# A change to a kernel

A Trainium2 kernel in raw Bass. Each change is traced through the code before it is run; then its result is given, and at the end why.

## The inputs

From the reference program:

~~~python
kernel_name = 'mk_perceiver_d4_seqx_r4_76f787'
~~~

The reference program's inputs, by name, type and shape:

~~~text
x: float32 [1, 128, 256]
ctx_1024: float32 [1, 12544, 256]
mask_BxS2_bf1: bool [1, 12544]
L0_xattn_Wq: float32 [256, 256]
L0_xattn_bq: float32 [256]
L0_xattn_Wk: float32 [256, 256]
L0_xattn_bk: float32 [256]
L0_xattn_Wv: float32 [256, 256]
L0_xattn_bv: float32 [256]
L0_xattn_Wo: float32 [256, 256]
L0_xattn_bo: float32 [256]
L0_attn_W_q: float32 [256, 256]
L0_attn_W_dkv: float32 [256, 64]
L0_attn_W_uk: float32 [64, 256]
L0_attn_W_uv: float32 [64, 256]
L0_attn_W_o: float32 [256, 256]
L0_attn_ln_gamma: float32 [64]
L0_attn_ln_beta: float32 [64]
L0_ffn_w_gate: float32 [768, 256]
L0_ffn_w_up: float32 [768, 256]
L0_ffn_w_down: float32 [256, 768]
L1_xattn_Wq: float32 [256, 256]
L1_xattn_bq: float32 [256]
L1_xattn_Wk: float32 [256, 256]
L1_xattn_bk: float32 [256]
L1_xattn_Wv: float32 [256, 256]
L1_xattn_bv: float32 [256]
L1_xattn_Wo: float32 [256, 256]
L1_xattn_bo: float32 [256]
L1_attn_w_qkv: float32 [256, 3072]
L1_attn_w_out: float32 [1024, 256]
L1_attn_b_out: float32 [256]
L1_attn_ln_gamma: float32 [256]
L1_attn_ln_beta: float32 [256]
L1_ffn_W1: float32 [8, 256, 1024]
L1_ffn_b1: float32 [8, 1024]
L1_ffn_W2: float32 [8, 1024, 256]
L1_ffn_b2: float32 [8, 256]
L1_ffn_Wr: float32 [256, 8]
L1_ffn_br: float32 [8]
L2_xattn_projection: float32 [64, 256]
L2_attn_Wqkv: float32 [16, 256, 48]
L2_attn_bqkv: float32 [16, 48]
L2_attn_Wout: float32 [256, 256]
L2_attn_bout: float32 [256]
L2_ffn_weight: float32 [256, 256]
L2_ffn_bias: float32 [256]
L3_xattn_Wq: float32 [256, 256]
L3_xattn_bq: float32 [256]
L3_xattn_Wk: float32 [256, 256]
L3_xattn_bk: float32 [256]
L3_xattn_Wv: float32 [256, 256]
L3_xattn_bv: float32 [256]
L3_xattn_Wo: float32 [256, 256]
L3_xattn_bo: float32 [256]
L3_xattn_theta: float32 [16]
L3_xattn_gate: float32 [256]
L3_attn_Wq: float32 [256, 256]
L3_attn_bq: float32 [256]
L3_attn_Wk: float32 [256, 256]
L3_attn_bk: float32 [256]
L3_attn_Wv: float32 [256, 256]
L3_attn_bv: float32 [256]
L3_attn_Wo: float32 [256, 256]
L3_attn_bo: float32 [256]
L3_ffn_Wg: float32 [4, 256]
L3_ffn_bg: float32 [4]
L3_ffn_Wi: float32 [1024, 256]
L3_ffn_Wo: float32 [256, 1024]
L3_ffn_A: float32 [4, 4, 256]
L3_ffn_B: float32 [4, 1024, 4]
~~~

## The kernel

This version passes the check below. Parts that the changes do not touch are left out, as marked.

~~~python
from contextlib import ExitStack
import numpy as np
import concourse.bass as bass
from concourse import mybir
ALU = mybir.AluOpType
ACT = mybir.ActivationFunctionType
F32 = mybir.dt.float32
F32R = mybir.dt.float32r
BF16 = mybir.dt.bfloat16
U8 = mybir.dt.uint8
U32 = mybir.dt.uint32
AX_X = mybir.AxisListType.X
P = 128
S = 128
D = 256
DC = D // P
T = 12544
H = 16
DH = D // H
HPB = P // DH
NT = T // P
BANK = 512
LARGEST = 3.0e38
# ... lines 24 to 30 stand in the diff
    "L0_attn": [("W_q", DC * D), ("W_q_swapped", DC * D), ("W_dkv", DC * 64), ("W_uk", D), ("W_uk_swapped", D),
                ("W_uv", D), ("W_o", DC * D), ("ln_gamma", 64), ("ln_beta", 64)],
    "L0_ffn": [("w_gate", 6 * D), ("w_up", 6 * D), ("w_down", 2 * 768)],
    "L1_xattn": XATTN_PACK,
# ... lines 35 to 37 left out
    "L2_attn": [("Wqk", DC * 2 * D), ("Wv", DC * D), ("Wout", DC * D), ("bqk", 4), ("bv", D), ("bout", D)],
    "L2_ffn": [("weight", DC * D), ("bias", D)],
    "L3_xattn": XATTN_PACK + [("Wq_swapped", DC * D), ("bq_swapped", DC)],
    "L3_attn": [("Wq", DC * D), ("Wk", DC * D), ("Wv", DC * D), ("Wo", DC * D), ("bqkv", 3 * DC), ("bo", D)],
    "L3_ffn": [("Wg", DC * 4), ("bg", 4), ("Wi", DC * 1024), ("Wo", 8 * D), ("A", DC * P), ("B", 1024)],
# ... lines 43 to 49 stand in the diff
    at, out = 0, {}
    for name, n in pack:
        out[name] = (at, at + n)
        at += n
    return out, at
IN_PARTS = {"L0_attn": columns(PACKS["L0_attn"])[1], "L0_ffn": columns(PACKS["L0_ffn"])[1],
            "L1_attn": columns(PACKS["L1_attn"])[0]["w_out"][0], "L3_attn": columns(PACKS["L3_attn"])[1]}
ARENA = 2 * columns(XATTN_PACK)[1] + columns(PACKS[QUANTIZED])[1]
def parts(layer):
    return -(-IN_PARTS[layer] // PART) if layer in IN_PARTS else 1
def weights_at(layer):
    if layer == QUANTIZED:
        return columns(XATTN_PACK)[1]
    return ARENA - columns(PACKS[layer])[1] if LAYERS.index(layer) % 2 else 0
def constants():
    p = np.arange(P)
    half = DH // 2
    inv_freq = (np.float32(1.0) / np.float32(10000.0) ** (np.arange(half, dtype=np.float32) / np.float32(half)))
    angle = np.arange(S, dtype=np.float32)[None, :] * inv_freq.astype(np.float32)[(p % DH) % half][:, None]
    sign = np.where(p % DH < half, -1.0, 1.0)[:, None]
    high = 390656.0 * 256
    fill = np.where(p == 0, high, np.where(p == 1, 1e8 - high, 0.0))[:, None] * np.ones((1, P))
    made = {
# ... lines 73 to 77 left out
        "turned": (p % DH < 2)[:, None],
# ... lines 79 to 84 left out
    def after(self, ins):
        self.n += 1
        ins.then_inc(self.sem, 1)
        self.eng.wait_ge(self.sem, self.n)
# ... lines 89 to 102 left out
        self.ps = self.ctx.enter_context(self.nc.psum_tensor(f"{self.name}_ps", [P, 8, BANK], F32))
# ... lines 104 to 109 left out
class Net:
    def __init__(self, nc, ctx, ins):
# ... lines 112 to 120 left out
        self.kv = ctx.enter_context(nc.sbuf_tensor("feature_sums", [64, D + 1], F32))
        self.turn = ctx.enter_context(nc.sbuf_tensor("turn", [P, 24], F32))
        self.arena = ctx.enter_context(nc.sbuf_tensor("weights", [P, ARENA], F32))
# ... lines 124 to 129 left out
    def w(self, layer, name, **split):
        at = weights_at(layer)
        a, b = columns(PACKS[layer])[0][name]
        v = self.arena[:, at + a:at + b]
        return v.rearrange("p (c n) -> p c n", **split) if split else v
# ... lines 135 to 150 left out
    def __init__(self, L, bank=7):
        self.L, self.net, self.bank = L, L.net, bank
# ... lines 153 to 161 left out
        L, x = self.L, self.net.x
# ... lines 163 to 166 left out
        L = self.L
# ... lines 168 to 171 left out
        L = self.L
# ... lines 173 to 178 left out
        L = self.L
# ... lines 180 to 185 left out
        L = self.L
# ... lines 187 to 191 left out
        self.L, self.tag, self.src, self.C, self.dst, self.bank = L, tag, src, C, dst, bank
    def tensor(self, pe, ready, n=1):
        L, C = self.L, self.C
# ... lines 195 to 200 left out
        L, C = self.L, self.C
# ... lines 202 to 209 left out
def project(pe, out, xT, W, cols, start=True, stop=True):
    C = W.shape[1]
    for c in range(C):
        last = pe.matmul(out, xT[:, c, :], W[:, c, cols], start=start and c == 0, stop=stop and c == C - 1)
    return last
# ... lines 215 to 217 left out
        last = pe.matmul(out, W[:, c, cols], xT[:, c, :], start=c == 0, stop=c == C - 1, skip_group_check=True)
    return last
def wide(ap, n):
    return ap.unsqueeze(2).broadcast_to([ap.shape[0], ap.shape[1], n])
def times(ap, m):
    return ap.unsqueeze(1).broadcast_to([ap.shape[0], m, ap.shape[1]])
class SelfAttention:
# ... lines 225 to 227 left out
        self.L, self.dh, self.scale, self.causal, self.units = L, dh, scale, causal, units
# ... lines 229 to 239 left out
        L, per = self.L, P // self.dh
# ... lines 241 to 247 left out
    def scores(self, pe, u):
        L, per, bank = self.L, P // self.dh, u % 2 * 2
# ... lines 250 to 252 left out
        for g in range(2):
            if self.causal:
                pe.matmul(L.ps[:, bank + g, :], L.net.ident_bf[:, :],
                          L.net.causal_bf[:, :, :].rearrange("p a b -> p (a b)"), start=True, stop=False,
                          skip_group_check=True)
# ... lines 258 to 263 left out
        L, dh = self.L, self.dh
# ... lines 265 to 272 left out
        L = self.L
# ... lines 274 to 292 left out
        L = self.L
# ... lines 294 to 305 left out
    def divide(self, dve, u):
        L, dh, width = self.L, self.dh, self.HEADS * self.dh
        dve.wait_ge(L["out_in_psum"], u + 1)
        dve.tensor_tensor(self.out[:, u * width:(u + 1) * width].rearrange("p (h n) -> p h n", n=dh),
                          L.ps[:, u % 2 * 2, 0:width].rearrange("p (h n) -> p h n", n=dh),
                          wide(self.den[:, u % 2, 1, :], dh), ALU.mult).then_inc(L["attended"], 1)
    def vector(self, dve, qT):
        L, o = self.L, self.L.order(dve, "attention_dve")
# ... lines 314 to 335 left out
class TransposedSelfAttention(SelfAttention):
    BANK_FREED = "centred"
    def output(self, pe, u):
        L, dh = self.L, self.dh
# ... lines 340 to 346 left out
        L = self.L
# ... lines 348 to 367 left out
        L = self.L
# ... lines 369 to 386 left out
    def vector(self, dve, qT):
        L, o = self.L, self.L.order(dve, "attention_dve")
        for u in range(self.units + 1):
            if u < self.units:
# ... lines 391 to 394 left out
                dve.tensor_tensor(self.p[:, u % 2, :, :], self.scores_psum(u), wide(self.mx[:, u % 2, :], S),
# ... lines 396 to 398 left out
            if u:
# ... lines 400 to 404 left out
                dve.tensor_tensor(p, p, wide(den[:, 1, :], S), ALU.mult).then_inc(L["p_divided"], 1)
KEYS = 2 * P
NCHUNK = T // KEYS
BLOCK = 4
LAG = BLOCK + 2
BLOCKS = -(-NCHUNK // BLOCK)
STEPS = NCHUNK + LAG + 1
# ... lines 412 to 424 stand in the diff
        free = E_BANKS if step < NCHUNK else E_BANKS + (KV_BANK,) if step < NCHUNK + 2 else TAIL_BANKS
        b = min(free, key=lambda i: (used.get(i, -1), free.index(i)))
        before.append(used.get(b, -1))
        used[b] = at[key] = len(at)
        bank.append(b)
# ... lines 430 to 441 stand in the diff
class CrossAttention:
    PIECES = 9
    PIECE_OPS = 7
    def __init__(self, L, causal=False, masked=False, turned=False, dequantizing=False):
        self.L, self.net, self.nc, self.dequantizing = L, L.net, L.nc, dequantizing
        self.causal, self.masked, self.turned = causal, masked, turned
        self.first = L.name == LAYERS[0]
# ... lines 449 to 457 left out
        self.v_ring = sb("v_ring", [P, V_RING, 2, H, DH + 1])
# ... lines 459 to 473 left out
        self.sums = chunk[0].rearrange("p (i n) -> p i n", n=S)
        self.o = chunk[1][:, 0:D]
        self.oT = chunk[2][:, 0:DC * S].rearrange("p (c n) -> p c n", n=S)
        self.rden = sb("rden", [S, H])
# ... lines 478 to 488 left out
    def w(self, name, **split):
        return self.net.w(self.L.name, name, **split)
# ... lines 491 to 493 left out
        L = self.L
# ... lines 495 to 498 left out
    def pack_keys(self, sp, m, quarter):
        L, s = self.L, m % 3
        if quarter == 0:
            sp.wait_ge(L["k_lo_ready"], m + 1)
            sp.wait_ge(L["tails_filled"], 80)
        if m >= 3:
            sp.wait_ge(L["e_filled"], E_AT["scores", m - 3, 4 + quarter] + 1)
        own = slice(32 * quarter, 32 * quarter + 32)
        sp.dma_start(self.k_packed[s][0:32, quarter, :, :].rearrange("p d t -> p (d t)").bitcast(F32),
                     self.k_ring[own, m % K_RING, 0, :, :].rearrange("p d t -> p (d t)").bitcast(F32))\
          .then_inc(L[f"packed{s}_{quarter}"], 16)
        sp.dma_start(self.k_packed[s][32:96, quarter, :, :].rearrange("p d t -> p (d t)").bitcast(F32),
                     self.k_ring[own, m % K_RING, :, :, :].rearrange("p a d t -> p a (d t)").bitcast(F32))\
          .then_inc(L[f"packed{s}_{quarter}"], 16)
    def load_key_mask(self, act, m):
        L, s = self.L, m % 3
# ... lines 515 to 517 left out
    def load_mask(self, act, n):
        L, s = self.L, n % 2
        if n >= 2:
            act.wait_ge(L["fill_ready"], n - 1)
        act.dma_start(self.mask_chunk[s][:, :],
                      self.mask_dram[0:1, n * KEYS:(n + 1) * KEYS].broadcast_to([P, KEYS]))\
           .then_inc(L[f"mask_loaded{s}"], 16)
    def load_shift(self, sp, b):
        L = self.L
        sp.wait_ge(L["e_drained"], E_AT["turned", b] + 1)
        sp.dma_start(self.q_packed[b % 2][96:98, :, :].bitcast(F32), self.stage_T[32:64, :].bitcast(F32))\
          .then_inc(L["shift_loaded"], 16)
    def fill_tails(self, sp):
        L, tail = self.L, slice(96, P)
# ... lines 532 to 539 left out
    def pack_queries(self, sp, quarter):
        L = self.L
# ... lines 542 to 549 left out
        sp.dma_start(heads(packed[32:96, :, :]), self.q_pairs[own, :, :, :]
                     .rearrange("r a (c h) n -> r a c (h n)", c=DC)[:, :, :, 2 * quarter * S:(2 * quarter + 2) * S])\
          .then_inc(L["q_packed_ready"], 16)
    def fill_queries(self, sp):
        L = self.L
        if self.masked:
# ... lines 556 to 560 left out
    def repeat_queries(self, sp):
        L = self.L
        sp.wait_ge(L["q_packed_ready"], 16 * (9 if self.masked else 8))
        sp.dma_start(self.q_packed[1][0:96, :, :].bitcast(F32), self.q_packed[0][0:96, :, :].bitcast(F32))\
# ... lines 565 to 571 stand in the diff
            i -= parts(name)
    def sync(self, sp):
        L, ins = self.L, self.net.ins
        if self.masked:
# ... lines 576 to 578 left out
        if self.masked:
# ... lines 580 to 582 left out
                  .then_inc(L["mask_stored"], 16)
            for r in range(4):
                sp.dma_start(self.fill_terms[32 * r:32 * r + 2, :].bitcast(F32), self.net.const("fill")[0:2, :])\
# ... lines 586 to 610 stand in the diff
        L, xnT = self.L, self.norm.xnT
        pe.wait_ge(L["xnT_ready"], 1)
        for c in range(DC):
            last = project_T(pe, L.ps[:, 0, c * S:(c + 1) * S], xnT, self.w("Wq", c=DC), slice(c * P, (c + 1) * P))
        if self.turned:
            for c in range(DC):
# ... lines 617 to 630 stand in the diff
            if n > V_APART:
                pe.wait_ge(L["v_drained"], n)
        if part == 2:
            if 1 <= n < V_APART:
# ... lines 635 to 641 stand in the diff
                last = pe.matmul(L.ps[:, KV_BANK, d * KEYS:(d + 1) * KEYS], wk[:, b, e, d * P:(d + 1) * P],
                                 x[:, a, e, :], start=start, stop=stop, skip_group_check=True)
            else:
# ... lines 645 to 651 stand in the diff
        if not 0 <= n < NCHUNK:
            return
        L, batch, slot, bank = self.L, 2 * n + d, n % K_RING, self.L.ps[:, M_BANK:M_BANK + 4, :]
        cornered = self.causal and n == NCHUNK - 1
        pe.wait_ge(L["q_heads_ready"], d + 1)
        if d == 0:
            pe.wait_ge(L["k_hi_ready"], n + 1)
            if self.masked:
                pe.wait_ge(L["fill_ready"], n + 1)
        for strips in ((0, 1), (2, 3)) if step < LAG else ((0, 1, 2, 3),):
            if batch:
                pe.wait_ge(L["batch_reduced"], 2 * (batch - 1) + strips[-1] // 2 + 1)
            if self.masked:
                for r in strips:
                    own = slice(32 * r, 32 * r + 2)
                    pe.matmul(bank[:, r, :], self.fill_terms[own, :], times(self.fill_rows[n % 2][own, :], 2), start=True,
                              stop=False, tile_position=(32 * r, 0), skip_group_check=True)
# ... lines 669 to 683 left out
    def pe_bank_free(self, pe, unit):
        L, bank = self.L, E_BANK[unit]
        if E_BEFORE[unit] >= 0:
            pe.wait_ge(L["e_drained"], E_BEFORE[unit] + 1)
        elif bank == KV_BANK:
            pe.wait_ge(L["v_drained"], NCHUNK)
        elif bank in E_BANKS:
            pe.wait_ge(L["v_drained"], V_APART)
        else:
            pe.wait_ge(L["batch_reduced"], 4 * NCHUNK)
    def pe_unit(self, pe, m, u):
        if not 0 <= m < NCHUNK:
            return
        L, s, half, quarter = self.L, m % 3, u // 4, u % 4
        unit = E_AT["scores", m, u]
        bank = E_BANK[unit]
        q = self.q_packed[m // BLOCK % 2]
        if u == 0 and m % BLOCK == 0:
            pe.wait_ge(L["shift_loaded"], 16 * (m // BLOCK + 1))
        if u == 0 and m == BLOCK:
            pe.wait_ge(L["q_repeated"], 32 if self.masked else 16)
        if half == 0:
            pe.wait_ge(L[f"packed{s}_{quarter}"], 32 * (m // 3 + 1))
        if u == 0 and self.masked:
            pe.wait_ge(L[f"key_mask_loaded{s}"], 16 * (m // 3 + 1))
        self.pe_bank_free(pe, unit)
        cornered = self.causal and m == NCHUNK - 1 and half == 1
        if cornered:
            pe.matmul(L.ps[:, bank, :], self.net.ident_bf[:, :],
                      self.net.causal_T_bf[:, :, :].rearrange("p a b -> p (a b)"), start=True, stop=False,
                      skip_group_check=True)
        for d in range(DC):
            pair = quarter + 4 * d
            last = pe.matmul(L.ps[:, bank, d * 2 * S:(d + 1) * 2 * S],
                             self.k_packed[s][:, quarter, d, half * P:(half + 1) * P],
                             q[:, 2 * pair:2 * pair + 2, :].rearrange("p h n -> p (h n)"), start=not cornered,
                             stop=True, skip_group_check=True)
        last.then_inc(L["e_filled"], 1)
    def pe_turned(self, pe, b):
        L, unit = self.L, E_AT["turned", b]
        pe.wait_ge(L["stage_ready"], b + 1)
        self.pe_bank_free(pe, unit)
        pe.transpose(L.ps[0:64, E_BANK[unit], 0:S], self.stage[:, :], self.net.const("identity"))\
          .then_inc(L["e_filled"], 1)
    def pe_factor(self, pe, b):
        L, unit = self.L, E_AT["factor", b]
# ... lines 730 to 739 left out
        L, t = self.L, 2 * m + half
# ... lines 741 to 749 left out
    def tensor(self, pe):
        L = self.L
# ... lines 752 to 755 left out
        pe.matmul(L.ps[:, ACC_BANK, :], self.net.zeros_bf[:, 0:P], self.net.zeros_bf[:, :], start=True, stop=True,
                  skip_group_check=True)
        if self.masked:
            pe.wait_ge(L["fill_terms_loaded"], 64)
        for step in range(STEPS):
            m = step - LAG
            b = block_turned(step)
            if m == 0:
                pe.wait_ge(L["q_packed_ready"], 16 * (9 if self.masked else 8))
                pe.wait_ge(L["v_ones_ready"], 1)
            if step < LAG - 1:
                self.pe_batch(pe, step, 0)
                self.pe_project(pe, step, 0)
                self.pe_project(pe, step, 1)
                self.pe_batch(pe, step, 1)
                self.pe_project(pe, step, 2)
                self.pe_project(pe, step, 3)
            elif step == LAG - 1:
                self.pe_project(pe, step, 0)
                self.pe_project(pe, step, 1)
                if self.first:
                    pe.wait_ge(L["constants_made"], 4)
                self.pe_turned(pe, b)
                self.pe_batch(pe, step, 0)
                self.pe_project(pe, step, 2)
# ... lines 781 to 788 stand in the diff
                self.pe_batch(pe, step, 0)
                self.pe_attend(pe, m - 1, 0)
                self.pe_attend(pe, m - 1, 1)
# ... lines 792 to 799 stand in the diff
                    self.pe_factor(pe, b)
                self.pe_unit(pe, m, 6)
                self.pe_batch(pe, step, 1)
                self.pe_unit(pe, m, 7)
            else:
                self.pe_unit(pe, m, 0)
                self.pe_unit(pe, m, 1)
# ... lines 807 to 834 stand in the diff
        L, t, quarter = self.L, 2 * m + u // 4, u % 4
        unit = E_AT["scores", m, u]
        if quarter == 0 and t >= P_RING:
            act.wait_ge(L["tile_attended"], t - P_RING + 1)
        act.wait_ge(L["e_filled"], unit + 1)
        act.activation(self.p[t % P_RING][:, 4 * quarter:4 * quarter + 4, :],
                       L.ps[:, E_BANK[unit], :].rearrange("p (h n) -> p h n", n=S), ACT.Exp)\
           .then_inc(L["e_drained"], 1)
    def act_drain_k(self, act, n):
        if n >= NCHUNK or self.masked:
            return
        L = self.L
# ... lines 847 to 849 left out
        for d in range(DC):
            last = act.activation(self.k_full[n % 2][:, d, :], L.ps[:, KV_BANK, d * KEYS:(d + 1) * KEYS],
                                  ACT.Identity, bias=self.w("bk")[:, d:d + 1])
        last.then_inc(L["k_full_ready"], 1)
    def act_drain_v(self, act, n):
        if n >= NCHUNK:
            return
        L = self.L
        act.wait_ge(L["v_in_psum"], n + 1)
        if n >= V_RING:
            act.wait_ge(L["tile_attended"], 2 * (n - V_RING) + 2)
        act.activation(self.v_ring[:, n % V_RING, :, :, 0:DH].rearrange("p t h n -> p (t h) n"),
                       L.ps[:, self.v_bank(n), :].rearrange("p (m n) -> p m n", n=DH), ACT.Copy)\
           .then_inc(L["v_drained"], 1)
    def act_turned(self, act, b):
        L, unit = self.L, E_AT["turned", b]
        act.wait_ge(L["e_filled"], unit + 1)
        if b:
            act.wait_ge(L["shift_loaded"], 16 * b)
        act.activation(self.stage_T[:, :], L.ps[0:64, E_BANK[unit], 0:S], ACT.Copy).then_inc(L["e_drained"], 1)
    def act_factor(self, act, b):
        L, unit = self.L, E_AT["factor", b]
        act.wait_ge(L["e_filled"], unit + 1)
        if b >= 2:
            act.wait_ge(L["rescaled"], b - 1)
        act.activation(self.factor[:, :], L.ps[:, E_BANK[unit], :], ACT.Exp).then_inc(L["e_drained"], 1)
# ... lines 876 to 879 left out
        L, net = self.L, self.net
# ... lines 881 to 888 left out
        L = self.L
# ... lines 890 to 897 left out
        L, c = self.L, n % 3
# ... lines 899 to 904 left out
        L = self.L
# ... lines 906 to 911 left out
        L = self.L
        act.wait_ge(L["q_heads_ready"], DC)
        act.activation(self.q_pairs[:, 1, :, :], self.q_hi[:, :, :].bitcast(F32), ACT.Copy).then_inc(L["q_copied"], 1)
    def scalar(self, act):
        L = self.L
# ... lines 917 to 925 left out
        if self.masked:
            act.wait_ge(L["mask_stored"], 32)
            self.load_mask(act, 0)
            self.load_mask(act, 1)
        for step in range(STEPS):
            m = step - LAG
            b = block_turned(step)
            if self.masked and step == LAG - 1:
                self.load_key_mask(act, 0)
            self.act_unit(act, m, 0)
            if self.masked and 0 < m + 1 < NCHUNK:
                self.load_key_mask(act, m + 1)
# ... lines 938 to 955 stand in the diff
            if step == DC:
                self.act_copy_queries(act)
        self.attended.scalar(act)
    def gpsimd(self, pool):
        L, ones = self.L, self.net.const("ones")
        self.wait_first(pool)
        self.norm.gpsimd(pool)
        def split_context(n):
            if n >= NCHUNK:
# ... lines 965 to 967 left out
            if n >= ROUNDED_APART:
                pool.wait_ge(L[f"ctx_loaded{c}"], 16 * (n // 3 + 1))
                pool.wait_ge(L["v_in_psum"], n - 2)
                pool.tensor_tensor(hi, self.ctx_chunk[c][:, :, :], wide(ones[:, 0:DC], KEYS), ALU.mult)\
# ... lines 972 to 975 left out
        def split_keys(n):
# ... lines 977 to 982 left out
            if old >= 0:
                for quarter in range(4):
                    pool.wait_ge(L[f"packed{old % 3}_{quarter}"], 32 * (old // 3 + 1))
                pool.wait_ge(L["batch_scored"], 4 * (old + 1))
            pool.tensor_tensor(hi, k[:, :, :], wide(ones[:, 0:DC], KEYS), ALU.mult).then_inc(L["k_hi_ready"], 1)
# ... lines 988 to 994 left out
        for step in range(NCHUNK):
# ... lines 996 to 1004 left out
    def dequantize(self, dve, o, i):
# ... lines 1006 to 1008 left out
        L = self.L
# ... lines 1010 to 1012 left out
        if op == 0:
            dve.wait_ge(self.net.loaded[LAYERS.index(QUANTIZED)], 16 * parts(QUANTIZED))
# ... lines 1015 to 1028 left out
        L, tn = self.L, self.net.turn
        for c in range(DC):
            dve.tensor_scalar(self.qT[:, c, :], L.ps[:, 0, c * S:(c + 1) * S], self.w("bq")[:, c:c + 1],
                              tn[:, 22 + c:23 + c], ALU.add, ALU.mult)
# ... lines 1033 to 1041 left out
        L, batch = self.L, 2 * n + d
# ... lines 1043 to 1047 left out
    def update_shift(self, dve, o, b):
        L, stage, first = self.L, self.stage, b % 2
        most = self.maxima[:, (BLOCK + 1) * (1 - first), :]
        one, two = stage[:, 32:48].bitcast(F32R), stage[:, 48:64].bitcast(F32R)
        dve.wait_ge(L["batch_reduced"], 4 * min(BLOCK * (b + 1), NCHUNK))
# ... lines 1053 to 1058 left out
        last = dve.tensor_tensor(self.shift[:, b % 2, :], stage[:, 32:48], stage[:, 48:64], ALU.add)
# ... lines 1060 to 1068 left out
        L, acc = self.L, self.L.ps[:, ACC_BANK, :]
# ... lines 1070 to 1075 left out
        L = self.L
# ... lines 1077 to 1088 left out
    def vector(self, dve):
        L, net = self.L, self.net
# ... lines 1091 to 1114 left out
                last = dve.tensor_scalar(self.qT[:, c, :], L.ps[:, 0, c * S:(c + 1) * S], self.w("bq")[:, c:c + 1],
                                         DH ** -0.5, ALU.add, ALU.mult)
            o.after(last)
        o.after(dve.tensor_copy(self.qT_halves[:, 0, :, :].bitcast(F32R), self.qT[:, :, :]))
        for c in range(DC):
            dve.tensor_tensor(self.q_hi[:, c * HPB:(c + 1) * HPB, :], times(self.qT_halves[:, 0, c, :], HPB),
                              wide(net.const("head16"), S), ALU.mult).then_inc(L["q_heads_ready"], 1)
# ... lines 1122 to 1126 left out
        for step in range(STEPS):
# ... lines 1128 to 1132 left out
            if step >= LAG - 1:
                self.reduce_batch(dve, step, 0)
            if step >= BLOCK + LAG and (step - LAG) % BLOCK == 0:
                self.rescale(dve, (step - LAG) // BLOCK)
            if self.dequantizing and step >= DEQUANTIZED_FROM:
                for i in range(2):
                    self.dequantize(dve, o, 2 * (step - DEQUANTIZED_FROM) + i)
            self.reduce_batch(dve, step, 1)
            if b is not None:
                self.update_shift(dve, o, b)
        if self.first:
            dve.wait_ge(net.second_part_loaded, 16)
        dve.wait_ge(L["tile_attended"], NT)
        dve.tensor_copy(self.sums[:, :, :], L.ps[:, ACC_BANK, :].rearrange("p (i n) -> p i n", i=4))\
           .then_inc(L["sums_ready"], 1)
# ... lines 1148 to 1156 stand in the diff
class TurnedWeights:
    SHAPES = (("w_gate", 6), ("w_up", 6), ("w_down", 2))
    def __init__(self, L):
        self.L, self.net = L, L.net
    def tensor(self, pe, n, banks):
        name, row_blocks = self.SHAPES[n]
        w = self.net.w(QUANTIZED, name, c=row_blocks)
# ... lines 1164 to 1168 left out
    def scalar(self, act, n, banks):
        w = self.net.w(QUANTIZED, self.SHAPES[n][0])
# ... lines 1171 to 1174 left out
class LatentAttention:
# ... lines 1176 to 1178 left out
        self.L, self.net, self.norm = L, L.net, NormRows(L)
# ... lines 1180 to 1187 left out
        self.oT = sb("oT", [P, DC, S])
        self.att = SelfAttention(L, DH, DH ** -0.5, True, 2, self.kT, self.v, self.o)
        self.attended = Transposed(L, "oT", self.o, DC, self.oT, 5)
    def w(self, name, **split):
        return self.net.w(self.L.name, name, **split)
    def sync(self, sp):
        self.net.load_weights(sp, LAYERS.index(self.L.name) + 1)
    def tensor(self, pe):
        L, xnT, n = self.L, self.norm.xnT, self.RANK
# ... lines 1197 to 1200 left out
        project(pe, L.ps[:, 0, 0:n], xnT, self.w("W_dkv", c=DC), slice(0, n)).then_inc(L["lat_in_psum"], 1)
# ... lines 1202 to 1224 left out
        project(pe, L.ps[:, 6, 0:D], self.oT, self.w("W_o", c=DC), slice(0, D)).then_inc(L["y_in_psum"], 1)
    def scalar(self, act):
        L = self.L
# ... lines 1228 to 1238 left out
        L, st = self.L, self.lat_stats
# ... lines 1240 to 1246 left out
        ps, net = self.L.ps, self.net
# ... lines 1248 to 1252 left out
    def vector(self, dve):
        L, net, st = self.L, self.net, self.lat_stats
# ... lines 1255 to 1273 left out
        dve.wait_ge(L["y_in_psum"], 1)
        o.after(dve.tensor_tensor(net.x[:, :], net.x[:, :], L.ps[:, 6, 0:D], ALU.add))
class CausalAttention:
    def __init__(self, L):
        self.L, self.net, self.norm = L, L.net, NormRows(L)
# ... lines 1279 to 1281 left out
        self.oT = sb("oT", [P, DC, S])
        self.att = SelfAttention(L, DH, DH ** -0.5, True, 2, self.kT, self.v, self.o)
        self.attended = Transposed(L, "oT", self.o, DC, self.oT, 5)
    def w(self, name, **split):
        return self.net.w(self.L.name, name, **split)
# ... lines 1287 to 1290 left out
    def tensor(self, pe):
        L, xnT = self.L, self.norm.xnT
# ... lines 1293 to 1295 left out
        for part in range(2):
# ... lines 1297 to 1301 left out
        project(pe, L.ps[:, 6, 0:D], xnT, self.w("Wv", c=DC), slice(0, D)).then_inc(L["v_in_psum"], 1)
# ... lines 1303 to 1307 left out
        project(pe, L.ps[:, 6, 0:D], self.oT, self.w("Wout", c=DC), slice(0, D)).then_inc(L["y_in_psum"], 1)
    def scalar(self, act):
        L = self.L
# ... lines 1311 to 1318 left out
    def vector(self, dve):
        L, net = self.L, self.net
# ... lines 1321 to 1330 left out
        dve.tensor_tensor(self.v[:, :], L.ps[:, 6, 0:D], self.w("bv"), ALU.add).then_inc(L["v_ready"], 1)
        self.att.vector(dve, self.qT)
        dve.wait_ge(L["y_in_psum"], 1)
        o.after(dve.tensor_tensor(net.x[:, :], net.x[:, :], L.ps[:, 6, 0:D], ALU.add))
        o.after(dve.tensor_tensor(net.x[:, :], net.x[:, :], self.w("bout"), ALU.add))
class FeatureSums:
    M = 64
# ... lines 1338 to 1342 left out
        self.L, self.net = L, L.net
        self.first, self.count = self.SHARES[L.name]
        ring = min(self.RING, self.count)
# ... lines 1346 to 1356 left out
        L, n, c = self.L, self.TILES, i % self.RING
# ... lines 1358 to 1370 left out
    def start(self, pe):
        pe.matmul(self.L.ps[:, 7, :], self.net.zeros_bf[:, 0:P], self.net.zeros_bf[:, :], start=True, stop=True,
                  skip_group_check=True)
    def logits(self, pe, i):
        L, M, c = self.L, self.M, i % self.RING
# ... lines 1376 to 1386 left out
        L = self.L
# ... lines 1388 to 1392 left out
    def sums(self, pe, i):
        L, M, c = self.L, self.M, i % self.RING
# ... lines 1395 to 1402 left out
    def add(self, dve):
        L, kv, part = self.L, self.net.kv[:, :], self.L.ps[0:self.M, 7, 0:D + 1]
        dve.wait_ge(L["chunk_summed"], self.count)
        if self.first:
            dve.tensor_tensor(kv, kv, part, ALU.add).then_inc(L["kv_ready"], 1)
        else:
            dve.tensor_copy(kv, part).then_inc(L["kv_ready"], 1)
        dve.wait_ge(L["kv_ready"], 1)
class WideAttention:
# ... lines 1412 to 1415 left out
        self.L, self.net, self.norm = L, L.net, NormRows(L, bank=4)
# ... lines 1417 to 1420 left out
        self.oT = sb("oT", [P, IC, S])
# ... lines 1422 to 1424 left out
    def w(self, name, **split):
        return self.net.w(self.L.name, name, **split)
# ... lines 1427 to 1437 left out
        L, st = self.L, self.y_stats
# ... lines 1439 to 1445 left out
    def tensor(self, pe):
        L, xnT, IC = self.L, self.norm.xnT, self.IC
# ... lines 1448 to 1457 left out
        for b in range(2):
            at = 2 * self.INNER + b * BANK
            project(pe, L.ps[:, 4 + b, :], xnT, qkv, slice(at, at + BANK)).then_inc(L["v_in_psum"], 1)
# ... lines 1461 to 1466 left out
        project(pe, L.ps[:, 0, 0:D], self.oT, self.w("w_out", c=IC), slice(0, D)).then_inc(L["y_in_psum"], 1)
    def scalar(self, act):
        L = self.L
# ... lines 1470 to 1479 left out
    def vector(self, dve):
        L, net, st = self.L, self.net, self.y_stats
# ... lines 1482 to 1495 left out
        dve.wait_ge(L["y_in_psum"], 1)
# ... lines 1497 to 1504 left out
class AbsoluteMaximum:
    def __init__(self, L, scales, bank):
        self.L, self.scales, self.bank = L, scales, bank
    def tensor(self, pe, k):
        L = self.L
        pe.wait_ge(L["row_absmax_ready"], k + 1)
        pe.matmul(L.ps[:, self.bank, 0:P], self.scales[:, k, 0:1].broadcast_to([P, P]), L.net.const("identity"),
                  start=True, stop=True, skip_group_check=True).then_inc(L["absmax_in_psum"], 1)
    def vector(self, dve, o, k, src):
        L, sc = self.L, self.scales
# ... lines 1515 to 1518 left out
class QuantizedGatedLayer:
    I = 768
    IC = I // P
    def __init__(self, L):
        self.L, self.net, self.norm = L, L.net, NormRows(L)
        sb, I = L.sb, self.I
# ... lines 1525 to 1530 left out
        self.oT = sb("oT", [P, self.IC, S])
# ... lines 1532 to 1542 left out
    def tensor(self, pe):
        L, f = self.L, self.features
# ... lines 1545 to 1565 left out
        project(pe, L.ps[:, 0, 0:D], self.oT, self.turned["w_down"], slice(0, D)).then_inc(L["y_in_psum"], 1)
    def scalar(self, act):
        L, f = self.L, self.features
# ... lines 1569 to 1577 left out
        L = self.L
# ... lines 1579 to 1581 left out
        L, sc = self.L, self.scales
# ... lines 1583 to 1588 left out
    def vector(self, dve):
        L, net, I = self.L, self.net, self.I
# ... lines 1591 to 1608 left out
        dve.wait_ge(L["y_in_psum"], 1)
# ... lines 1610 to 1613 left out
class ExpertLayer:
# ... lines 1615 to 1617 left out
        self.L, self.net, self.norm = L, L.net, NormRows(L)
# ... lines 1619 to 1626 left out
        L, E, ins = self.L, self.E, self.net.ins
# ... lines 1628 to 1635 left out
    def tensor(self, pe):
        L, xnT, E = self.L, self.norm.xnT, self.E
# ... lines 1638 to 1640 left out
        project(pe, L.ps[:, 6, 0:E], xnT, self.net.w(L.name, "Wr", c=DC), slice(0, E)).then_inc(L["logits_in_psum"], 1)
# ... lines 1642 to 1669 left out
        L, E = self.L, self.E
# ... lines 1671 to 1686 left out
        L, net, E, r = self.L, self.net, self.E, self.route
# ... lines 1688 to 1711 left out
        self.L, self.net, self.turn = L, L.net, L.net.turn
# ... lines 1713 to 1717 left out
        L, tn = self.L, self.turn
# ... lines 1719 to 1724 left out
        L, tn = self.L, self.turn
# ... lines 1726 to 1732 left out
        for k, quarter in ((0, 0.0), (2, 0.25)):
# ... lines 1734 to 1745 left out
        L, tn, net = self.L, self.turn, self.net
# ... lines 1747 to 1756 left out
class FeatureAttention:
    M = FeatureSums.M
    def __init__(self, L):
        self.L, self.net, self.norm = L, L.net, NormRows(L, bank=4)
# ... lines 1761 to 1774 left out
    def tensor(self, pe):
        L, M, f = self.L, self.M, self.features
# ... lines 1777 to 1793 left out
        pe.matmul(L.ps[:, 5, 0:D + 1], self.rf_q[:, :], self.net.kv[:, :], start=True, stop=True)\
          .then_inc(L["y_in_psum"], 1)
    def scalar(self, act):
        L, M, f = self.L, self.M, self.features
# ... lines 1798 to 1808 left out
    def vector(self, dve):
        L, net = self.L, self.net
# ... lines 1811 to 1815 left out
        dve.wait_ge(L["y_in_psum"], 1)
# ... lines 1817 to 1820 left out
class Float8Layer:
    MOST = 448.0
    def __init__(self, L):
        self.L, self.net, self.norm = L, L.net, NormRows(L)
# ... lines 1825 to 1836 left out
        L = self.L
# ... lines 1838 to 1840 left out
    def tensor(self, pe):
        L = self.L
# ... lines 1843 to 1847 left out
        project(pe, L.ps[:, 0, 0:D], xq, self.wq[:, :].rearrange("p (c n) -> p c n", c=DC), slice(0, D))\
            .then_inc(L["y_in_psum"], 1)
    def quantize(self, dve, o, k, out, src):
        L, sc, n = self.L, self.scales, src.shape[1]
# ... lines 1852 to 1863 left out
    def vector(self, dve):
# ... lines 1865 to 1873 left out
        dve.wait_ge(L["y_in_psum"], 1)
# ... lines 1875 to 1878 left out
class LinearAttention:
# ... lines 1880 to 1890 left out
    def tensor(self, pe):
# ... lines 1892 to 1901 left out
        project(pe, L.ps[:, 3, 0:D], self.qkvT[:, 0, :, :], self.net.w(L.name, "Wo", c=DC), slice(0, D))\
            .then_inc(L["y_in_psum"], 1)
# ... lines 1904 to 1910 left out
    def vector(self, dve):
# ... lines 1912 to 1937 left out
        dve.wait_ge(L["y_in_psum"], 1)
        dve.tensor_tensor(self.y[:, :], L.ps[:, 3, 0:D], net.w(L.name, "bo"), ALU.add).then_inc(L["y_ready"], 1)
        dve.wait_ge(L["gelu_ready"], 1)
        o.after(dve.tensor_tensor(net.x[:, :], net.x[:, :], self.y[:, :], ALU.add))
class AdaptedExpertLayer:
# ... lines 1943 to 1957 left out
    def w(self, name, **split):
        return self.net.w(self.L.name, name, **split)
# ... lines 1960 to 1970 left out
    def tensor(self, pe):
# ... lines 1972 to 1975 left out
        project(pe, L.ps[:, 6, 0:E], xnT, self.w("Wg", c=DC), slice(0, E)).then_inc(L["logits_in_psum"], 1)
        project_T(pe, L.ps[:, 7, 0:S], xnT, self.w("A", c=DC), slice(0, P)).then_inc(L["low_in_psum"], 1)
# ... lines 1978 to 1992 left out
        project(pe, L.ps[:, 6, 0:D], self.hT, self.w("Wo", c=self.HC), slice(0, D)).then_inc(L["y_in_psum"], 1)
# ... lines 1994 to 2011 left out
    def vector(self, dve):
# ... lines 2013 to 2043 left out
        dve.wait_ge(L["y_in_psum"], 1)
# ... lines 2045 to 2089 left out
def cols(v):
    return v.reshape(-1, P).T
def each(v):
    return np.broadcast_to(v.reshape(1, -1), (P, v.size))
def padded(a):
    return np.concatenate([a, np.zeros((P - a.shape[0], a.shape[1]), a.dtype)])
def swapped_halves(w, half):
    order = np.arange(DH)
    order[:half], order[half:2 * half] = np.arange(half, 2 * half), np.arange(half)
    return w.reshape(w.shape[0], H, DH)[:, :, order].reshape(w.shape[0], D)
def packed(g):
# ... lines 2101 to 2107 stand in the diff
        return got
    a = lambda k: g(f"L0_attn_{k}")
    qkv = g("L2_attn_Wqkv").transpose(1, 0, 2)
# ... lines 2111 to 2116 left out
    return {
        "L0_xattn": xattn("L0_xattn", False),
        "L0_attn": {"W_q": rows(a("W_q")), "W_q_swapped": rows(swapped_halves(a("W_q"), 8)),
                    "W_dkv": rows(a("W_dkv")), "W_uk": padded(a("W_uk")),
                    "W_uk_swapped": padded(swapped_halves(a("W_uk"), 8)), "W_uv": padded(a("W_uv")),
                    "W_o": rows(a("W_o")), "ln_gamma": each(a("ln_gamma")), "ln_beta": each(a("ln_beta"))},
# ... lines 2123 to 2142 left out
    def g(name):
        return np.asarray(inputs[name])
# ... lines 2145 to 2172 left out
~~~

## The check

Each version is built for the chip and then run in the instruction-level simulator with its race detector on. The run must end, and the outputs must be finite and agree with the reference within bounds. A version can fail by a data race, a semaphore race, a deadlock, NaN or inf, wrong values, a read of memory that it has not written, or a refusal by the build. The simulator fills memory that was never written with NaN and refuses most reads of bytes that still belong to an earlier tile. The race detector takes semaphore waits and drains, with what follows from them, as order. Queue order serves between TensorE's matmuls and transposes, except in the row-tile case below; on another engine it does not order a compute instruction's write after an earlier compute instruction's read, whatever the distance. It also counts as data races, when nothing orders them, two engines on one PSUM bank and 32-partition quadrant, reads included; two matmuls from different row tiles of one tiling mode into one bank and quadrant; and two Pool instructions in which different Q7 cores both read or both write the same 16 partitions, the cores being counted from each operand's start partition. A wait on an engine's compute instruction covers its earlier compute instructions. Most reads of SBUF or PSUM bytes last written under another tensor's name are refused, padding included.

## Change 1, to the kernel above

~~~diff
--- before.py
+++ after.py
@@ -24,7 +24,7 @@
 NEG = -1.0e30
 ROUND = 12582912.0
 XATTN_PACK = [("Wq", DC * D), ("Wk", DC * D), ("bq", DC), ("bk", DC), ("Wv", DC * D), ("Wo", DC * D),
-              ("bv", D), ("bo", D)]
+              ("bv", DC), ("bo", D)]
 FIRST_PART = 2 * DC * D + 2 * DC
 PACKS = {
     "L0_xattn": XATTN_PACK,
@@ -43,7 +43,7 @@
 }
 LAYERS = list(PACKS)
 QUANTIZED = "L0_ffn"
-PART = 512
+PART = 1024
 CONSTS = [("identity", P), ("ones", P), ("causal", P), ("causal_T", P), ("rope_cos", S), ("rope_sin", S),
           ("head16", 8), ("head32", 4), ("neg_half", 1), ("fill", P), ("turned", 1), ("turn_sign", 1)]
 def columns(pack):
@@ -412,13 +412,17 @@
 K_RING, V_RING, P_RING = LAG + 1, LAG + 2, 3
 V_APART = LAG - 1
 ROUNDED_APART = LAG
-DEQUANTIZED_FROM = 18
+DEQUANTIZED_FROM = 17
 E_BANKS, M_BANK, KV_BANK, ACC_BANK = (0, 1), 2, 6, 7
 TAIL_BANKS = E_BANKS + (KV_BANK,) + tuple(range(M_BANK, M_BANK + 4))
 def turn_step(b):
     return min(BLOCK * b + LAG - 1, NCHUNK + 2)
 def block_turned(step):
     return next((b for b in range(BLOCKS) if turn_step(b) == step), None)
+def turned_before(step):
+    return 3 if step < NCHUNK else 5
+def factor_before(step):
+    return 6 if step < NCHUNK else 8
 def e_order():
     at, bank, before, used = {}, [], [], {}
     def unit(key, step):
@@ -430,12 +434,12 @@
     for step in range(STEPS):
         m = step - LAG
         b = block_turned(step)
-        for u in range(8):
-            if u == 3 and b is not None:
+        for u in range(9):
+            if u == turned_before(step) and b is not None:
                 unit(("turned", b), step)
-            if u == 6 and b:
+            if u == factor_before(step) and b:
                 unit(("factor", b), step)
-            if 0 <= m < NCHUNK:
+            if u < 8 and 0 <= m < NCHUNK:
                 unit(("scores", m, u), step)
     return at, bank, before
 E_AT, E_BANK, E_BEFORE = e_order()
@@ -565,7 +569,7 @@
           .then_inc(L["q_repeated"], 16)
     def weight_parts(self, sp, step):
         ahead = ["L0_attn", QUANTIZED] if self.dequantizing else [LAYERS[LAYERS.index(self.L.name) + 1]]
-        i = step - 4
+        i = step - 8
         for name in ahead:
             if 0 <= i < parts(name):
                 self.net.load_weights_part(sp, name, i)
@@ -586,25 +590,31 @@
                   .then_inc(L["fill_terms_loaded"], 16)
         for step in range(STEPS):
             m, b = step - LAG + 2, block_turned(step)
-            if step + 3 < NCHUNK and step < LAG:
+            if step + 3 < NCHUNK and step < LAG + 2:
                 self.load_context(sp, step + 3)
             if step == 0:
                 self.fill_tails(sp)
             if step == 1:
                 self.fill_queries(sp)
+            if 1 <= step < 3:
                 for quarter in range(4):
-                    self.pack_keys(sp, 0, quarter)
+                    self.pack_keys(sp, step - 1, quarter)
             if 3 <= step < 5:
                 self.pack_queries(sp, 2 * step - 6)
                 self.pack_queries(sp, 2 * step - 5)
-            if 0 < m < NCHUNK:
+            if b == 0:
+                self.load_shift(sp, 0)
+            if step == LAG - 1:
+                for quarter in range(4):
+                    self.pack_keys(sp, 2, quarter)
+            if step == LAG:
+                self.repeat_queries(sp)
+            if 2 < m < NCHUNK:
                 for quarter in range(4):
                     self.pack_keys(sp, m, quarter)
-            if b is not None:
+            if b:
                 self.load_shift(sp, b)
-            if step == LAG:
-                self.repeat_queries(sp)
-            if step + 3 < NCHUNK and step >= LAG:
+            if step + 3 < NCHUNK and step >= LAG + 2:
                 self.load_context(sp, step + 3)
             self.weight_parts(sp, step)
     def pe_queries(self, pe):
@@ -617,14 +627,14 @@
                 last = project_T(pe, L.ps[:, M_BANK, c * S:(c + 1) * S], xnT, self.w("Wq_swapped", c=DC),
                                  slice(c * P, (c + 1) * P))
         last.then_inc(L["q_in_psum"], 1)
-    def pe_project(self, pe, n, part):
+    def pe_project(self, pe, n, part, first=0, end=6):
         if n >= NCHUNK:
             return
         L, x, (wk, wv) = self.L, self.ctx_halves[n % 3], self.w_halves
         terms = [(a, b, e) for a, b in ((0, 0), (0, 1), (1, 0)) for e in range(DC)]
         if n == 0:
             pe.wait_ge(L["wk_ready" if part < 2 else "wv_ready"], 1)
-        if part == 0:
+        if part == 0 and first == 0:
             pe.wait_ge(L["ctx_split"], n + 1)
             if 1 <= n <= V_APART:
                 pe.wait_ge(L["k_full_ready"], n)
@@ -635,7 +645,7 @@
                 pe.wait_ge(L["v_drained"], n)
             if n >= V_APART:
                 pe.wait_ge(L["k_full_ready"], n + 1)
-        for a, b, e in terms:
+        for a, b, e in terms[first:end]:
             start, stop = (a, b, e) == terms[0], (a, b, e) == terms[-1]
             if part < 2:
                 d = part
@@ -645,7 +655,7 @@
                 t = part - 2
                 last = pe.matmul(L.ps[:, self.v_bank(n), t * D:(t + 1) * D], x[:, a, e, t * P:(t + 1) * P], wv[:, b, e, :],
                                  start=start, stop=stop, skip_group_check=True)
-        if part % 2:
+        if part % 2 and end == 6:
             last.then_inc(L["k_in_psum" if part == 1 else "v_in_psum"], 1)
     def pe_batch(self, pe, step, d):
         n = step - 1
@@ -781,8 +791,9 @@
                 self.pe_project(pe, step, 3)
                 self.pe_batch(pe, step, 1)
             elif step < NCHUNK:
-                self.pe_project(pe, step, 0)
+                self.pe_project(pe, step, 0, 0, 4)
                 self.pe_unit(pe, m, 0)
+                self.pe_project(pe, step, 0, 4, 6)
                 self.pe_project(pe, step, 1)
                 self.pe_unit(pe, m, 1)
                 self.pe_unit(pe, m, 2)
@@ -792,8 +803,8 @@
                 if b is not None:
                     self.pe_turned(pe, b)
                 self.pe_unit(pe, m, 3)
+                self.pe_unit(pe, m, 4)
                 self.pe_project(pe, step, 2)
-                self.pe_unit(pe, m, 4)
                 self.pe_unit(pe, m, 5)
                 self.pe_project(pe, step, 3)
                 if b:
@@ -807,28 +818,34 @@
                 self.pe_unit(pe, m, 2)
                 if step == NCHUNK:
                     self.pe_attend(pe, m - 1, 0)
-                if b is not None:
-                    self.pe_turned(pe, b)
                 self.pe_unit(pe, m, 3)
                 self.pe_batch(pe, step, 0)
                 self.pe_attend(pe, m - 1, 1)
                 self.pe_unit(pe, m, 4)
+                if b is not None:
+                    self.pe_turned(pe, b)
                 self.pe_unit(pe, m, 5)
+                self.pe_unit(pe, m, 6)
+                self.pe_unit(pe, m, 7)
                 if b:
                     self.pe_factor(pe, b)
-                self.pe_unit(pe, m, 6)
-                self.pe_unit(pe, m, 7)
                 self.pe_attend(pe, m, 0)
                 self.pe_batch(pe, step, 1)
         if self.first:
             pe.wait_ge(self.net.second_part_loaded, 16)
+        for c in range(DC):
+            pe.matmul(L.ps[:, 2, 0:D], self.w("bv")[:, c:c + 1].broadcast_to([P, S]), self.w("Wo", c=DC)[:, c, :],
+                      start=c == 0, stop=False, skip_group_check=True)
         pe.wait_ge(L["sums_ready"], 1)
         for i in range(4):
             last = pe.transpose(L.ps[:, 0, i * S:(i + 1) * S], self.sums[:, i, :], self.net.const("identity"))
         last.then_inc(L["sums_in_psum"], 1)
         self.attended.tensor(pe, L["o_ready"])
         self.attended.wait(pe)
-        project(pe, L.ps[:, 2, 0:D], self.oT, self.w("Wo", c=DC), slice(0, D)).then_inc(L["y_in_psum"], 1)
+        for c in range(DC):
+            last = pe.matmul(L.ps[:, 2, 0:D], self.oT[:, c, :], self.w("Wo", c=DC)[:, c, :], start=False, stop=c == DC - 1,
+                             skip_group_check=True)
+        last.then_inc(L["y_in_psum"], 1)
     def act_unit(self, act, m, u):
         if not 0 <= m < NCHUNK:
             return
@@ -938,18 +955,17 @@
             self.act_unit(act, m, 1)
             self.act_drain_k(act, step)
             self.act_unit(act, m, 2)
-            if b is not None:
-                self.act_turned(act, b)
-            self.act_unit(act, m, 3)
-            if self.masked and 2 <= step + 2 < NCHUNK:
-                self.load_mask(act, step + 2)
-            self.act_unit(act, m, 4)
-            self.act_unit(act, m, 5)
-            self.act_drain_v(act, step)
-            if b:
-                self.act_factor(act, b)
-            self.act_unit(act, m, 6)
-            self.act_unit(act, m, 7)
+            for u in range(3, 9):
+                if u == turned_before(step) and b is not None:
+                    self.act_turned(act, b)
+                if u == factor_before(step) and b:
+                    self.act_factor(act, b)
+                if u < 8:
+                    self.act_unit(act, m, u)
+                if self.masked and u == 3 and 2 <= step + 2 < NCHUNK:
+                    self.load_mask(act, step + 2)
+                if u == 5:
+                    self.act_drain_v(act, step)
             self.act_round_context(act, step + 3)
             if step < DC:
                 self.act_low_queries(act, step)
@@ -1148,9 +1164,8 @@
         dve.wait_ge(L["sums_in_psum"], 1)
         sums = L.ps[:, 0, :].rearrange("p (h n) -> p h n", n=32)
         o.after(dve.reciprocal(self.rden[:, :], sums[:, :, DH]))
-        o.after(dve.tensor_tensor(self.o[:, :].rearrange("p (h n) -> p h n", n=DH), sums[:, :, 0:DH],
-                                  wide(self.rden[:, :], DH), ALU.mult))
-        dve.tensor_tensor(self.o[:, :], self.o[:, :], self.w("bv"), ALU.add).then_inc(L["o_ready"], 1)
+        dve.tensor_tensor(self.o[:, :].rearrange("p (h n) -> p h n", n=DH), sums[:, :, 0:DH], wide(self.rden[:, :], DH),
+                          ALU.mult).then_inc(L["o_ready"], 1)
         o.after(dve.tensor_tensor(net.x[:, :], net.x[:, :], self.w("bo"), ALU.add))
         dve.wait_ge(L["y_in_psum"], 1)
         o.after(dve.tensor_tensor(net.x[:, :], net.x[:, :], L.ps[:, 2, 0:D], ALU.add))
@@ -2101,7 +2116,7 @@
     def xattn(n, turn):
         w = (lambda a: a) if n == "L0_xattn" else (lambda a: a.T)
         got = {k: rows(w(g(f"{n}_{k}"))) for k in ("Wq", "Wk", "Wv", "Wo")}
-        got |= {"bq": cols(g(f"{n}_bq")), "bk": cols(g(f"{n}_bk")), "bv": each(g(f"{n}_bv")), "bo": each(g(f"{n}_bo"))}
+        got |= {"bq": cols(g(f"{n}_bq")), "bk": cols(g(f"{n}_bk")), "bv": cols(g(f"{n}_bv")), "bo": each(g(f"{n}_bo"))}
         if turn:
             got |= {"Wq_swapped": rows(swapped_halves(w(g(f"{n}_Wq")), 1)),
                     "bq_swapped": cols(swapped_halves(g(f"{n}_bq")[None, :], 1)[0])}
~~~

### Trace

1. The diff, in order.
- `XATTN_PACK`: "bv" goes from D to DC columns. This moves "bo" and alters `ARENA` and `weights_at`.
- `PART` goes from 512 to 1024. This alters `parts()` and the semaphore targets `16 * parts`.
- `DEQUANTIZED_FROM` goes from 18 to 17.
- `turned_before` and `factor_before` reorder `e_order` in steps from NCHUNK on.
- `weight_parts` uses `i = step - 8`.
- SP `sync`: pack_keys 1 and 2, load_shift(0), repeat_queries and load_context move.
- `pe_project` takes a term range, and part 0 is split around unit 0 in KV_BANK.
- PE middle steps: unit 4 goes ahead of part 2.
- PE tail: the turned and factor units go later.
- PE end: bv @ Wo is accumulated into bank 2 before `sums_ready`, then oT @ Wo is added to it.
- ACT: the loop `range(3, 9)`.
- DVE: the add of bv is gone, and `o_ready` sits on the divide.
- Host: bv is packed with `cols`.

2. Unit order. NCHUNK = 12544/256 = 49, LAG = 6, STEPS = 56, BLOCKS = 13. turn_step(11) = 49 and turn_step(12) = 51, so both fall in the tail. For those steps `e_order` puts turned before unit 5 and factor after unit 7. PE issues 4, turned, 5, 6, 7, factor. ACT drains turned at u = 5 and factor at u = 8. In middle steps turned precedes unit 3 and factor precedes unit 6 on all three sides. `act_drain_v` still follows unit 5. The `e_filled` and `e_drained` counts agree.

3. Are the shifts still in time? Turned(11) comes at step 49, and unit (44, 0) at step 50 waits for `shift_loaded` 192. Turned(12) comes at step 51, and its first user m = 48 is at step 54. SP issues load_shift(12) after pack_keys(47), which waits for scores (44, 7) of step 50. There is no cycle.

4. The split projection. `pe_project(step, 0, 0, 4)` issues terms 0 to 3 with start on term 0. Unit 0 then writes bank 0 or 1, and terms 4 and 5 finish in bank 6. Bits in bank 6 are not cleared by a start in another bank, since the Trainium skill's PSUM page limits the zero region to the output's own bank. `first == 0` keeps the part 0 waits single. The increment still follows part 1 with `end == 6`. This closes.

5. SP order. pack_keys(1) at step 2 waits for `k_lo_ready` 2; contexts 3, 4 and 5 are already issued by then. load_shift(0) at step 5 needs PE's turned(0), which needs batches up to chunk 3, and none of these needs SP's pack(2). pack(2) then follows, `repeat_queries` comes at step 6, and pack(3) at step 7 (`m = step - 4`) waits for scores (0, 4..7) of PE step 6. Packs 0, 1, 2, 3, … each occur once, so 32 per slot use holds. load_context(10) moves ahead of pack(3); PE steps 6, 7 and 8 have packs 0, 1 and 2 already. No cycle appears in the printed lines.

6. The bias matmul. `self.w("bv")[:, c:c+1].broadcast_to([P, S])` is a stationary operand with free step 0, the form that `AbsoluteMaximum.tensor` also uses. With `cols`, partition p of column c holds bv[c*128+p], matching row p of Wo chunk c, so the product is bv @ Wo on every row. start is set on c = 0 only, and the later oT products have start=False. Is bank 2 still being read by ACT at that point? The preceding `pe_attend` of the last tile has to follow the Exp of unit (48, 7), but its waits are left out. Weights past FIRST_PART are covered by `second_part_loaded`, waited for just above when `self.first`.

7. Arena layout, summed in columns. Old XATTN_PACK: 4*512 + 2 + 2 + 256 + 256 = 2564. New: 2048 + 2 + 2 + 2 + 256 = 2310. L0_ffn: 6*256 + 6*256 + 2*768 = 4608. L0_attn: 512 + 512 + 128 + 256 + 256 + 256 + 512 + 64 + 64 = 2560.
Old ARENA = 2*2564 + 4608 = 9736. L0_ffn lay at 2564 to 7172, and L0_attn at 9736 - 2560 = 7176 to 9736. Four columns were free between them.
New ARENA = 2*2310 + 4608 = 9228. L0_ffn, by `return columns(XATTN_PACK)[1]`, lies at 2310 to 6918. L0_attn, index 1 and therefore odd, lies at 9228 - 2560 = 6668 to 9228. Columns 6668 to 6918 now belong to both: the last 250 of w_down and the first 250 of W_q.

8. Are the two ever live together? `ahead = ["L0_attn", QUANTIZED] if self.dequantizing` loads both during the same layer. L0_attn has ceil(2560/1024) = 3 parts, at steps 8, 9 and 10. L0_ffn has 5, at steps 11 to 15. With 1024-column parts, L0_attn part 0 writes 6668 to 7692 at step 8 and L0_ffn part 4 writes 6406 to 6918 at step 15. W_q is read in the next layer, so it is live while w_down lands on it.

9. Does anything order those two DMAs? Both are issued by SP. The Trainium skill's DMA page says that two DMAs on one engine or queue are not ordered and that only the completion semaphore orders them. SP's printed waits from step 8 to 15 are on `e_filled`, `e_drained` and `k_lo_ready`, which come from PE, ACT and the key split. None of these depends on L0_attn's load semaphore, which belongs to the next layer's readers. The body of `load_weights_part` is left out. A wait there on the L0_attn load would order the writes, yet W_q would still be overwritten and the result would be wrong.

10. Dequantizing. Op 0 at DVE step 17 waits for `16 * parts(QUANTIZED)`, five parts, issued by step 15. The 9*7 = 63 ops at two per step end at step 48, in time. The wait is on L0_ffn's load semaphore, not on L0_attn's.

11. Other space. L1_xattn, index 3, starts at 9228 - 2310 = 6918, exactly where L0_ffn ends. Only L0_attn is too wide for the shrunken end region: 2560 against 2310.

12. Weighing. The reordering and the bias matmul hold as far as printed. The shared 250 columns follow from arithmetic on every schedule: two DMA writes to the same SBUF bytes, with no printed wait on L0_attn's load semaphore between them. The race should be reported first; wrong values would follow if an unseen wait ordered the loads.

Verdict before the run: it fails with a data race (chance of passing: 4 in 100).

### Result

The version failed with a data race.

~~~text
RaceCondition: Single-core race (core 0)
WRITE(weights) without proper synchronization with prior op WRITE(weights) that updates L1_attn_w_out_loaded to 16, but this WRITE only waited on L1_attn_w_out_loaded >= 0 since its last clear or decrement (98 increments before that are not counted). Both are SDMA packets (numbered per (queue, engine) ring, over the whole run, in the order their producers registered them): prior is packets on HWDGE queue of SP (qSPDynamicHW) engines 0,1,2,3,4,5,6,7,8,9,10,11,12,13,14,15 (#977 on engine 0); current is packets on HWDGE queue of SP (qSPDynamicHW) engines 0,1,2,3,4,5,6,7,8,9,10,11,12,13,14,15 (#98 [cut]
Prior Instruction I-19695 :  SP DMACopy out=[dt.float32@weights_set+6912:[[9228, 128], [1, 2048]]] in=[dt.float32@in_pack_L1_attn_set+6912:[[8960, 128], [1, 2048]]] queue=qSPDynamicHW mode=Copy oob_is_err=True cce_op=AluOpType.bypass single_packet=False ant_dge_precooked=True  update:S[L1_attn_w_out_loaded]+=16
Current Instruction I-19700 :  SP DMACopy out=[dt.float32@weights_set+8884:[[9228, 128], [1, 344]]] in=[dt.float32@in_pack_L1_ffn_set:[[344, 128], [1, 344]]] queue=qSPDynamicHW mode=Copy oob_is_err=True cce_op=AluOpType.bypass single_packet=False ant_dge_precooked=True  update:S[L1_ffn_weights_loaded]+=16
~~~

## Trying a fix

Prior I-19695 writes 2048 columns of L1_attn's w_out from 6912, up to 8960. Current I-19700 writes L1_ffn's 344 columns from 8884 up to 9228. They share columns 8884 to 8960, and the second DMA has waited for no completion of the first; one queue does not order two writes. L1_attn sits at 0 and L1_ffn at ARENA - 344. Shrinking "bv" to DC columns cut XATTN_PACK from 2564 to 2310 and ARENA from 9736 to 9228, below 8960 + 344 = 9304. The same slip makes L0_ffn (2310 to 6918) overlap L0_attn (from 6668), as step 7 found; that pair needs 2310 + 4608 + 2560 = 9478. A wait would still leave weights overwritten, so ARENA must cover both sums.

~~~diff
--- before.py
+++ after.py
@@ -55,5 +55,6 @@
 IN_PARTS = {"L0_attn": columns(PACKS["L0_attn"])[1], "L0_ffn": columns(PACKS["L0_ffn"])[1],
             "L1_attn": columns(PACKS["L1_attn"])[0]["w_out"][0], "L3_attn": columns(PACKS["L3_attn"])[1]}
-ARENA = 2 * columns(XATTN_PACK)[1] + columns(PACKS[QUANTIZED])[1]
+ARENA = max(columns(XATTN_PACK)[1] + columns(PACKS[QUANTIZED])[1] + columns(PACKS["L0_attn"])[1],
+            columns(PACKS["L1_attn"])[1] + columns(PACKS["L1_ffn"])[1])
 def parts(layer):
     return -(-IN_PARTS[layer] // PART) if layer in IN_PARTS else 1
~~~

ARENA becomes 9478, still 258 columns below the size that fitted before. L0_attn starts at 6918, where L0_ffn ends; L1_ffn starts at 9134, past 8960; L1_xattn starts at 7168, past the 6912 columns of L1_attn loaded beside it. The later printed neighbours are far smaller. What remains is a fault hidden behind this one, chiefly the early bias product in bank 2, whose preceding waits and the bank of self.attended are left out. A pass is likely. Chance of passing: 86 in 100.

The patched version passed the check.

The run confirms that the race goes once `ARENA` covers both sums; the patched version was not run on a chip. It cures the fault: the L1 loads lie 174 columns apart and L0_attn starts where L0_ffn ends, with no order added. It gives up 250 columns of the smaller arena. The first sum, 9478, already exceeds the second, 9304. The placing of L1_attn rests on left-out lines and the message.

## Why change 1 failed

The Trainium skill's DMA page decides the case: sharing an engine or queue does not order a DMA's write after an earlier DMA's write, so on shared bytes the second needs a wait from which the first's completion follows, such as one on its completion semaphore. Before change 1 no order was needed, since the two loads lay 432 columns apart by slack alone. A chip could be harmed as well: L1_attn's `w_out` or L1_ffn's weights could be corrupted, depending on which write lands last (not run).

The trace in hindsight. The pair it blamed is not the reported one, though the root, the shrunken `ARENA`, is. Step 7 decided it: L0_attn at 6668 and L0_ffn ending at 6918 do share 250 columns.

Step 11 is false: "Only L0_attn is too wide for the shrunken end region". L1_attn and L1_ffn do not fit together either; L1_attn's pack was left out, and the message supplies both widths.

Step 9 is false in its list, "are on `e_filled`, `e_drained` and `k_lo_ready`": `pack_keys` also waits on `tails_filled`. Step 6's bank question rests on left-out waits. The L0 pair's loads are issued earlier, in L0_xattn, and the run went on past them without a report, so the detector did not find that pair to race. The patched version lacks that overlap, and its pass also bears out step 12's view that the reordering and the bias matmul hold.

To carry over. When a pack shrinks and a shared arena's size is computed from it, recompute both ends of every pair of packs that are loaded or live at the same time, because a sum that covered the widest pair may have done so only by slack.
